# A change to a kernel

A Trainium2 kernel in raw Bass. Each change is traced through the code before it is run; then its result is given, and at the end why.

## The inputs

From the reference program:

~~~python
kernel_name = 'mk_hybrid_d1_jaxref_r8_9cba43'
~~~

The reference program's inputs, by name, type and shape:

~~~text
L0_attn_a_x: float32 [32, 256, 128]
L0_attn_a_Wq: float32 [128, 128]
L0_attn_a_Wk: float32 [128, 128]
L0_attn_a_Wv: float32 [128, 128]
L0_attn_a_Walpha: float32 [128, 16]
L0_attn_a_Wbeta: float32 [128, 16]
L0_attn_a_A_log: float32 [16]
L0_attn_a_dt_bias: float32 [16]
L0_attn_a_Wgate: float32 [128, 128]
L0_attn_a_Wout: float32 [128, 128]
L0_attn_a_rms_w: float32 [8]
L0_attn_b_W_qkv: float32 [128, 384]
L0_attn_b_W_q_lsr: float32 [16, 8, 32]
L0_attn_b_W_k_lsr: float32 [16, 8, 32]
L0_attn_b_lsr_core: float32 [16, 32]
L0_attn_b_W_o: float32 [128, 128]
L0_ffn_Wg: float32 [128, 8]
L0_ffn_W1: float32 [8, 128, 512]
L0_ffn_b1: float32 [8, 512]
L0_ffn_W2: float32 [8, 512, 128]
L0_ffn_b2: float32 [8, 128]
~~~

## The kernel

This version passes the check below. Parts that the changes do not touch are left out, as marked.

~~~python
import math
from contextlib import ExitStack
import concourse.bass as bass
from concourse import mybir
F32 = mybir.dt.float32
F16 = mybir.dt.float16
BF16 = mybir.dt.bfloat16
ALU = mybir.AluOpType
ACT = mybir.ActivationFunctionType
AX_X = mybir.AxisListType.X
P = 128
E = 128
H = 16
D = E // H
B = 32
T = 256
HG = 4
HL = H // HG
TC = 16
NC = T // TC
Q = 4
W = TC * B
SD = HL * D * D
LN_EPS = 1e-5
# ... lines 25 to 47 stand in the diff
    def __init__(self, nc):
        self.nc, self.stack, self.all = nc, ExitStack(), []
    def get(self, name):
        self.all.append(self.stack.enter_context(self.nc.semaphore(name)))
# ... lines 52 to 59 left out
def setup_masks(nc, ctx, ident, head_ones):
    masks = ctx.enter_context(nc.semaphore("masks"))
    with nc.Block() as block:
        @block.gpsimd
        def _(pool):
            pool.memset(ident[:, :], 0.0).then_inc(masks, 1)
            pool.memset(head_ones[:, :], 1.0).then_inc(masks, 1)
# ... lines 67 to 75 left out
def scan(nc, ctx, A, ident, head_ones, bank, folding, raw):
    with ExitStack() as tmp:
        def sb(name, shape, dt=F32):
            return tmp.enter_context(nc.sbuf_tensor(name, shape, dt))
        def sem(name):
            return ctx.enter_context(nc.semaphore(name))
        ps_t, ps_k, ps_q, ps_d, ps_a, ps_g, ps_n, ps_o = bank
        eps_ln = sb("eps_ln", [P, 1])
        eps_rms = sb("eps_rms", [P, 1])
        one = sb("one", [P, 1])
        floor, minus_floor = sb("floor", [P, 1]), sb("minus_floor", [P, 1])
        wout_rms = sb("wout_rms", [P, E])
        k_bias = sb("k_bias", [P, 1])
# ... lines 89 to 95 stand in the diff
        xres = [sb(f"xres{p}", [P, Q, E]) for p in range(2)]
        x1 = [sb(f"x1_{p}", [P, Q, E]) for p in range(2)]
# ... lines 98 to 117 stand in the diff
        decayed = sb("decayed", [P, SD])
        sq = sb("sq", [P, TC, SD])
        osq = sb("osq", [P, W])
        olog, orinv, ounit, oE, og = (sb(n, [P, W]) for n in ("olog", "orinv", "ounit", "oE", "og"))
        consts = sem("consts")
        weights = sem("weights")
        per_head = sem("per_head")
        out_weights = sem("out_weights")
        neg_a_exp = sem("neg_a_exp")
# ... lines 127 to 132 stand in the diff
        centered = sem("centered")
        prep_dve, post_dve, prep_act, post_act, prep_pe, post_pe, prep_pool, post_pool = (
            sem(n) for n in ("prep_dve", "post_dve", "prep_act", "post_act", "prep_pe", "post_pe",
                             "prep_pool", "post_pool"))
# ... lines 137 to 140 left out
        sq_ready = sem("sq_ready")
        def prep_at(names, c, name):
            return c * len(names) + names.index(name) + 1
# ... lines 144 to 150 left out
        def ahead(i, p):
            if isinstance(i, int) and i == NC // 2 - 1 and p:
                return None
            return (i, 1) if p == 0 else (i + 1, 0)
# ... lines 155 to 158 left out
        xc = A["x"].rearrange("b (c q l) e -> c l b q e", q=Q, l=4)
# ... lines 160 to 162 left out
        def _(sp):
            def load(i, p):
                c = 2 * i + p
                wait(sp, prep_pe, prep_at(PREP_PE, c - 2, "xT") if not (isinstance(c, int) and c < 2) else 0)
                for l in range(4):
                    sp.dma_start(xin[p][32 * l:32 * l + 32, :, :], xc[c, l]).then_inc(x_in[p], 16)
            def load_res(i, p):
                c = 2 * i + p
                wait(sp, post_pe, prep_at(POST_PE, c - 2, "out") if not (isinstance(c, int) and c < 2) else 0)
                for l in range(4):
                    sp.dma_start(xres[p][32 * l:32 * l + 32, :, :], xc[c, l]).then_inc(x_res[p], 16)
            def store(i, p):
                c = 2 * i + p
                sp.wait_ge(post_act, prep_at(POST_ACT, c, "x1"))
# ... lines 177 to 186 stand in the diff
            sp.dma_start(wout[:, :], A["Wout"]).then_inc(out_weights, 16)
            for hh in range(H):
                sp.dma_start(rmsw[D * hh:D * hh + D, :], A["rms_w"].rearrange("(p o) -> p o", o=1)).then_inc(out_weights, 16)
            def chunk(i, p):
                if i + 1 < NC // 2:
                    load(i + 1, p)
                if not (isinstance(i, int) and i == NC // 2 - 1 and p == 1):
# ... lines 194 to 204 left out
        @block.gpsimd
        def _(pool):
            pool.memset(wab[:, :], 0.0).then_inc(consts, 1)
            pool.memset(eps_ln[:, :], LN_EPS).then_inc(consts, 1)
# ... lines 209 to 214 stand in the diff
            pool.memset(floor[:, :], 1e-24 * float(2 ** LOG_SHIFT)).then_inc(consts, 1)
            pool.memset(minus_floor[:, :], -1e-24).then_inc(consts, 1)
            folding.constants(pool)
            def prep(name, i, p):
                c = 2 * i + p
                g = nc.gpsimd
                if name == "gate":
                    pool.wait_ge(prep_act, prep_at(PREP_ACT, c, "gate_rows"))
# ... lines 223 to 237 stand in the diff
                                          kS[p][:, :].rearrange("p (th i) -> p th i", i=D),
                                          mab[p][:, :, :].rearrange("p t h -> p (t h)").unsqueeze(2)
                                          .to_broadcast([P, TC * HL, D]), ALU.mult)
                ins.then_inc(prep_pool, 1)
            def post(name, i, p):
                c = 2 * i + p
                if name == "o_unit":
                    pool.wait_ge(post_act, prep_at(POST_ACT, c, "o_rinv"))
                    ins = nc.gpsimd.tensor_tensor(ounit[:, :], oE[:, :], orinv[:, :], ALU.mult)
                else:
                    pool.wait_ge(post_pool, prep_at(POST_POOL, c, "o_unit"))
                    if not (isinstance(c, int) and c == 0):
                        pool.wait_ge(post_pe, prep_at(POST_PE, c - 1, "out"))
                    ins = nc.gpsimd.tensor_tensor(og[:, :], ounit[:, :], gE[p][:, :], ALU.mult)
                ins.then_inc(post_pool, 1)
            for name in PREP_POOL:
                prep(name, 0, 0)
            def chunk(i, p):
                c = 2 * i + p
# ... lines 257 to 263 stand in the diff
                    nc.gpsimd.tensor_tensor(
                        sq[:, t, :].rearrange("p (h i j) -> p h i j", h=HL, i=D),
                        states[:, t, :].rearrange("p (h i j) -> p h i j", h=HL, i=D),
                        qb.to_broadcast([P, HL, D, D]), ALU.mult).then_inc(sq_ready, 1)
# ... lines 268 to 279 left out
        def _(pe):
            def turn(i, p):
                c = 2 * i + p
                pe.wait_ge(x_in[p], 64 * (i + 1))
                if c > 0:
                    pe.wait_ge(prep_dve, prep_at(PREP, c - 1, "ab_scan"))
                for q in range(Q):
                    ins = nc.tensor.transpose(ps_t[:, P * q:P * q + P], xin[p][:, q, :], ident[:, :])
                ins.then_inc(prep_pe, 1)
            def center_and_square(i, p):
                c = 2 * i + p
# ... lines 291 to 297 stand in the diff
                nc.tensor.matmul(ps_q[:, :], mean_ones[:, :], xsq[:, :], start=True, stop=True).then_inc(prep_pe, 1)
            def prep(i, p):
# ... lines 300 to 324 stand in the diff
                if n == 0 and behind(i, p):
                    pe.wait_ge(post_dve, c)
                pe.wait_ge(sq_ready, c * TC + (n + 1) * w)
# ... lines 328 to 332 left out
            def o_norm(i, p):
                c = 2 * i + p
                pe.wait_ge(post_act, prep_at(POST_ACT, c, "o_sq"))
                nc.tensor.matmul(ps_o[:, :], head_ones[:, :], osq[:, :], start=True, stop=True).then_inc(post_pe, 1)
            def out_proj(i, p):
                c = 2 * i + p
                pe.wait_ge(post_pool, prep_at(POST_POOL, c, "o_gated"))
                pe.wait_ge(post_act, prep_at(POST_ACT, c, "o_log"))
# ... lines 341 to 344 left out
                    ins = nc.tensor.matmul(ps_o[:, P * q:P * q + P], og[:, P * q:P * q + P], wout_rms[:, :],
                                           start=False, stop=(q == Q - 1))
                ins.then_inc(post_pe, 1)
# ... lines 348 to 356 stand in the diff
                if ahead(i, p):
                    center_and_square(*ahead(i, p))
                if behind(i, p):
                    o_sum(*behind(i, p), OQ - 1)
                if ahead(i, p):
                    prep(*ahead(i, p))
                if behind(i, p):
                    bi, bp = behind(i, p)
                    if not (isinstance(i, int) and i == 0):
# ... lines 366 to 374 stand in the diff
                    out_proj(*behind(i, p))
                o_sum(i, p, 2)
                if i + 1 < NC // 2:
# ... lines 378 to 381 left out
            pe.wait_ge(post_act, prep_at(POST_ACT, NC - 2, "x1"))
# ... lines 383 to 385 left out
            out_proj(NC // 2 - 1, 1)
        @block.scalar
        def _(act):
# ... lines 389 to 404 stand in the diff
                elif name == "x_sq":
                    need(prep_pe, PREP_PE, "xc")
                    ins = nc.scalar.activation(xsq[:, :], ps_k[:, :], ACT.Square)
                elif name == "x_log":
                    need(prep_pe, PREP_PE, "var")
                    ins = nc.scalar.activation(xlog[:, :], ps_q[:, :], ACT.Ln, bias=eps_ln[:, :])
                elif name == "x_rinv":
                    need(prep_act, PREP_ACT, "x_log")
# ... lines 413 to 422 left out
                elif name == "gate_exp":
                    need(prep_act, PREP_ACT, "gate_abs")
                    ins = nc.scalar.activation(gexp[:, :], gabs[:, :], ACT.Exp, scale=-1.0)
                elif name == "gate_ln":
                    need(prep_act, PREP_ACT, "gate_exp")
                    ins = nc.scalar.activation(gln[:, :], gexp[:, :], ACT.Ln, bias=one[:, :])
                elif name == "gate_sig":
                    need(prep_dve, PREP, "gate_log")
                    if not (isinstance(c, int) and c == 0):
                        act.wait_ge(prep_pool, prep_at(PREP_POOL, c - 1, "gate"))
# ... lines 433 to 457 stand in the diff
                ins.then_inc(prep_act, 1)
            def post(name, i, p):
                c = 2 * i + p
                if name == "o_sq":
                    act.wait_ge(post_dve, prep_at(POST, c, "o_rows"))
                    ins = nc.scalar.activation(osq[:, :], oE[:, :], ACT.Square)
                elif name == "o_log":
                    act.wait_ge(post_pe, prep_at(POST_PE, c, "o_norm"))
                    ins = nc.scalar.activation(olog[:, :], ps_o[:, :], ACT.Ln, scale=1.0 / D, bias=eps_rms[:, :])
                elif name == "x1":
                    act.wait_ge(post_pe, prep_at(POST_PE, c, "out"))
# ... lines 469 to 471 left out
                else:
                    act.wait_ge(post_act, prep_at(POST_ACT, c, "o_log"))
# ... lines 474 to 477 left out
            def chunk(i, p):
                c = 2 * i + p
                for t in range(TC):
                    wait(act, state_ready, c * TC + t)
                    if t == 0:
                        act.wait_ge(prep_act, prep_at(PREP_ACT, c, "alpha"))
# ... lines 484 to 492 left out
                    if ahead(i, p):
                        for name in PREP_ACT:
                            if PREP_ACT_STEP[name] == t:
                                prep(name, *ahead(i, p))
            run_chunks(act, chunk)
            for name in POST_ACT:
# ... lines 499 to 505 stand in the diff
                def need(what):
                    dve.wait_ge(prep_dve, prep_at(PREP, c, what))
                def act_did(what):
                    dve.wait_ge(prep_act, prep_at(PREP_ACT, c, what))
                def pe_did(what):
                    dve.wait_ge(prep_pe, prep_at(PREP_PE, c, what))
                aview = aS[:, :].rearrange("p (t r) -> p t r", t=TC)
                def hl(x):
                    return x.unsqueeze(1).to_broadcast([P, TC, HL])
                v = nc.vector
                if name == "xn":
                    act_did("x_rinv")
                    ins = v.tensor_tensor(xn[:, :], ps_k[:, :], xrinv[:, :], ALU.mult)
                elif name == "v_scan":
                    pe_did("v")
                    ins = v.transpose(vS[:, :], ps_n[:, :])
# ... lines 522 to 550 stand in the diff
                elif name == "beta_den":
                    act_did("beta_exp")
                    ins = v.tensor_scalar(eb1[:, :, :], eb[:, :, :], -1.0, -1.0, ALU.mult, ALU.add)
                elif name == "minus_beta":
# ... lines 555 to 561 stand in the diff
                elif name == "u_rec":
                    need("u_plus_2")
                    ins = v.reciprocal(urec[:, :, :], u2[:, :, :])
                elif name == "s":
                    need("u_rec")
                    ins = v.tensor_tensor(s1[:, :, :], u[:, :, :], urec[:, :, :], ALU.mult)
                elif name == "s2":
# ... lines 569 to 581 left out
                elif name == "dt":
                    need("log1p")
                    ins = v.scalar_tensor_tensor(dtt[:, :, :], poly[:, :, :], 2.0, zp[:, :, :], ALU.mult, ALU.add)
                elif name == "decay_log":
                    need("dt")
                    ins = v.tensor_tensor(dlog[:, :, :], dtt[:, :, :], hl(neg_a[:, :]), ALU.mult)
                ins.then_inc(prep_dve, 1)
            def post(name, i, p):
                c = 2 * i + p
                dve.wait_ge(o_sums, OQ * (c + 1))
# ... lines 592 to 602 stand in the diff
            nc.vector.tensor_scalar(wout_rms[:, :], wout[:, :], rmsw[:, 0:1], None, ALU.mult).then_inc(wout_ready, 1)
            LINKS = 3
            def chunk(i, p):
                c = 2 * i + p
# ... lines 607 to 616 left out
                for t in range(TC):
# ... lines 618 to 623 left out
                    wait(dve, state_ready, c * TC + t)
                    if t == 0:
                        dve.wait_ge(prep_pool, prep_at(PREP_POOL, c, "k_scaled"))
                    v.tensor_tensor(prod[p][:, t, :, 0:D].rearrange("p (h i) j -> p h i j", h=HL), hij(prev),
                                    kabS[p][:, 32 * t:32 * t + 32].rearrange("p (h j) -> p h j", h=HL).unsqueeze(2)
                                    .to_broadcast([P, HL, D, D]), ALU.mult).then_inc(chain, 1)
                    side(4 * t)
                    dve.wait_ge(chain, base + 1)
                    v.tensor_reduce(delta, prod[p][:, t, :, :], AX_X, ALU.add).then_inc(chain, 1)
                    side(4 * t + 1)
                    dve.wait_ge(chain, base + 2)
                    v.tensor_tensor(hij(outer),
                                    delta.rearrange("p (h i) -> p h i", h=HL).unsqueeze(3)
                                    .to_broadcast([P, HL, D, D]), kt, ALU.mult).then_inc(chain, 1)
                    side(4 * t + 2)
                    dve.wait_ge(chain, base + 3)
                    dve.wait_ge(decay_ready, c * TC + t + 1)
                    if behind(i, p) and t % (TC // OQ) == 0:
                        dve.wait_ge(sq_ready, (c - 1) * TC + t + TC // OQ)
                    v.tensor_tensor(states[:, t, :], decayed[:, :], outer, ALU.add).then_inc(state_ready, 1)
# ... lines 644 to 651 left out
FC = F // P
NT = B * T // P
BS = 256
# ... lines 655 to 658 left out
TQ = 8
# ... lines 660 to 662 left out
SPLIT = 8.0
HSPLIT = 4.0
class Experts:
    def __init__(self, sb, sem):
        self.w1 = [sb(f"w1_{n}", [P, NX, FC, P], F16) for n in "hl"]
        self.w2 = [sb(f"w2_{n}", [P, NX, FC, P], F16) for n in "hl"]
# ... lines 669 to 677 left out
        self.before = sb("before", [P, P], F16)
# ... lines 679 to 689 left out
        self.A = A
# ... lines 691 to 696 left out
def setup_experts(nc, ctx, sb, open_block, A, X, early, ident, bank):
    def sem(name):
        return ctx.enter_context(nc.semaphore(name))
# ... lines 700 to 704 left out
        sem(n) for n in ("small_in", "b2_in", "high", "low", "masked", "iotas", "copied", "turned"))
    block = open_block()
    @block.sync
    def _(sp):
        sp.dma_start(X.wgate[:, :], A["Wg"]).then_inc(small_in, 16)
        sp.dma_start(biases[:, :], A["b1"].rearrange("e (c p) -> (e c) p", c=FC)).then_inc(small_in, 16)
        sp.dma_start(X.b2[:, :, :].rearrange("p e d -> p (e d)"),
                     A["b2"].rearrange("e d -> (e d)").partition_broadcast(P)).then_inc(b2_in, 16)
# ... lines 713 to 734 left out
    def _(act):
        for k, w in enumerate((X.w1, X.w2)):
            act.wait_ge(raw_in[k], 16)
            nc.scalar.activation(w[0][:, :, :, :].rearrange("p e c d -> p (e c d)"),
                                 raw[k][:, :, :].rearrange("p e f -> p (e f)"), ACT.Copy,
                                 scale=2.0 ** SPLIT).then_inc(high, 1)
# ... lines 741 to 769 left out
def ffn(nc, ctx, A, X, ident, bank, name, src, dst=None, early=None):
    with ExitStack() as tmp:
        def sb(n, shape, dt=F32):
            return tmp.enter_context(nc.sbuf_tensor(f"{name}_{n}", shape, dt))
        def sem(n):
            return own.get(f"{name}_{n}")
        own = Semaphores(nc)
        x_all = sb("x_all", [P, NT, E])
        xn = [sb(f"xn{p}", [P, Q, E]) for p in range(2)]
# ... lines 779 to 782 left out
        xT = [sb(f"xT{p}", [P, W]) for p in range(2)]
# ... lines 784 to 805 left out
        hh, hl = ([sb(f"{n}{p}", [P, FC, BS], F16) for p in range(2)] for n in ("hh", "hl"))
# ... lines 807 to 820 left out
        fetched, before = X.fetched, 32 * (NB // AHEAD) * X.calls
# ... lines 822 to 912 left out
        def _(pe):
# ... lines 914 to 938 left out
            nc.tensor.matmul(bank[3][:, :], X.before[:, :], mk, start=True, stop=True).then_inc(sums, 1)
            nc.tensor.matmul(bank[4][:, :], X.all16[:, :], mk, start=True, stop=True).then_inc(sums, 1)
# ... lines 941 to 1001 left out
        def _(act):
            nc.scalar.preload_act_table_set("natural_log_exp_and_others")
            act.wait_ge(eps_set, 2)
            def norm(i, p):
                g = 2 * i + p
                act.wait_ge(aggr, g + 1)
                nc.scalar.activation(lnv[p][:, :], mv[p][:, :, 1], ACT.Ln, bias=eps[:, :]).then_inc(rstd_s, 1)
                act.wait_ge(rstd_s, 2 * g + 1)
                nc.scalar.activation(rstd[p][:, :], lnv[p][:, :], ACT.Exp, scale=-0.5).then_inc(rstd_s, 1)
            def copy(i, p):
# ... lines 1012 to 1015 left out
                nc.scalar.activation(xT[p][:, :], bank[6 * p][:, :], ACT.Copy).then_inc(xTr, 1)
                act.wait_ge(xnr, g + 1)
                nc.scalar.dma_start(normt[g], xn[p][:, :, :]).then_inc(xn_kept[p], 16)
# ... lines 1019 to 1025 left out
            nc.scalar.activation(ex[:, :], d[:, :], ACT.Exp).then_inc(ex_s, 1)
            def is_tile(u):
                if u >= OH:
                    act.wait_ge(counted, u - OH + 1)
                for q in ACT_TILES:
                    t = u * TQ + q
                    ins = nc.scalar.activation(isa[u % OH][:, q, 1, :], X.slot_tile[:, :], ACT.Abs,
                                               scale=X.nth[:, t:t + 1], bias=minus_tile[:, t:t + 1])
                ins.then_inc(far, 1)
                act.wait_ge(far, u + 1)
                for q in ACT_TILES:
                    t = u * TQ + q
                    ins = nc.scalar.activation(isa[u % OH][:, q, 0, :], isa[u % OH][:, q, 1, :], ACT.Relu,
                                               scale=-1.0, bias=X.nth[:, t:t + 1])
# ... lines 1040 to 1042 left out
            def rows(i, p):
# ... lines 1044 to 1048 left out
                nc.scalar.activation(isa[u % OH][:, :, 1, :], isa[u % OH][:, :, 0, :], ACT.Copy, scale=X.row[:, :]).then_inc(rowed, 1)
# ... lines 1050 to 1058 left out
            def relu(i, p, e):
# ... lines 1060 to 1062 left out
                for c in range(FC):
                    act.wait_ge(h_ps, FC * j + c // 2 * 2 + 2)
                    nc.scalar.activation(h32[b][:, c, :], bank[2 + 2 * b + c // 2][:, BS * (c % 2):BS * (c % 2) + BS],
                                         ACT.Relu, bias=X.b1[:, bass.ds(e, 1), c],
                                         scale=2.0 ** (HSPLIT - SPLIT)).then_inc(h_relu, 1)
# ... lines 1068 to 1085 left out
        def _(dve):
# ... lines 1087 to 1148 left out
            dve.wait_ge(sums, 2)
# ... lines 1150 to 1174 left out
            def onehot(i, p):
# ... lines 1176 to 1178 left out
                for q in range(TQ):
                    at = bass.ds(u * TQ + q, 1)
# ... lines 1181 to 1227 left out
            def rows(i, p, e):
# ... lines 1229 to 1232 left out
                v.scalar_tensor_tensor(ys[p][:, :, :], bank[6 + b][:, 0:BS].rearrange("p (r d) -> p r d", d=P),
                                       2.0 ** (-HSPLIT - SPLIT), X.b2[:, bass.ds(e, 1), :].to_broadcast([P, BR, P]),
                                       ALU.mult, ALU.add).then_inc(ys_s, 1)
# ... lines 1236 to 1263 left out
TB = T // P
# ... lines 1265 to 1270 left out
        self.wq = [sb(f"wq_{n}", [P, HG, P], F16) for n in "hl"]
        self.wk = [sb(f"wk_{n}", [P, HG, P], F16) for n in "hl"]
        self.wv = [sb(f"wv_{n}", [P, P], F16) for n in "hl"]
# ... lines 1274 to 1276 left out
        self.k_bias = sb("k_const", [P, 1])
# ... lines 1278 to 1281 left out
class Folding:
    def __init__(self, nc, ctx, tmp, A, X, ident, head_ones, bank):
        def sb(name, shape, dt=F32):
            return tmp.enter_context(nc.sbuf_tensor(name, shape, dt, side="right"))
        def sem(name):
            return ctx.enter_context(nc.semaphore(name))
        self.nc, self.A, self.X, self.ident, self.head_ones = nc, A, X, ident, head_ones
# ... lines 1289 to 1305 left out
    def loads(self, sp):
        A = self.A
# ... lines 1308 to 1311 left out
        for h in range(H):
            sp.dma_start(self.core[D * h:D * h + D, :], A["core"][h, :].partition_broadcast(D)).then_inc(self.loaded, 16)
# ... lines 1314 to 1362 left out
    def queries(self, dve):
# ... lines 1364 to 1373 left out
        v.tensor_tensor(self.fold[:, :], self.ps_core[:, 0:P], self.head_ones[:, :], ALU.mult).then_inc(self.folded, 1)
# ... lines 1375 to 1408 left out
def attention(nc, ctx, A, X, experts, ident, bank, src, mid, dst):
    with ExitStack() as tmp:
        def sb(n, shape, dt=F32):
            return tmp.enter_context(nc.sbuf_tensor(f"att_{n}", shape, dt))
        def sem(n):
            return own.get(f"att_{n}")
# ... lines 1415 to 1423 left out
        xn = sb("xn", [P, TB, E])
# ... lines 1425 to 1457 left out
        def at(names, b, name):
# ... lines 1459 to 1489 left out
        def _(sp):
# ... lines 1491 to 1497 left out
            def load_res(i, p):
                b = NBUF * i + p
                if not under(b, 2):
                    sp.wait_ge(tail_dve, at(TAIL_DVE, b - 2, "out"))
# ... lines 1502 to 1513 left out
            def place(i, p, n):
                b = NBUF * i + p
                sp.wait_ge(maxi_dve, at(MAXI, b, f"rows{n}"))
# ... lines 1517 to 1519 left out
            def store(i, p):
                b = NBUF * i + p
                sp.wait_ge(tail_dve, at(TAIL_DVE, b, "out"))
# ... lines 1523 to 1605 left out
        def _(pe):
            mm = nc.tensor.matmul
            def front(i, p):
                b = NBUF * i + p
                xn_written(pe, b)
                if not under(b, 2):
                    pe.wait_ge(maxi_dve, at(MAXI, b - 2, "rows0"))
# ... lines 1613 to 1615 left out
            def proj(name, i, p):
# ... lines 1617 to 1621 left out
                elif name == "q23":
                    if not under(b, 2):
                        pe.wait_ge(maxi_dve, at(MAXI, b - 2, "rows1"))
# ... lines 1625 to 1638 left out
            def s_pass(i, p, h):
# ... lines 1640 to 1649 left out
                mm(ps[:, P:3 * P].rearrange("p (a n) -> p a n", a=2), X.identb[:, :],
                   X.mask_ts[:, :].unsqueeze(1).to_broadcast([P, 2, P]), start=False, stop=True).then_inc(s_ps, 1)
            def turn_max(i, p, n):
                b = NBUF * i + p
                maxima_split(pe, b, n)
                if n == 0:
# ... lines 1656 to 1659 left out
                    else:
                        pe.wait_ge(tail_dve, at(TAIL_DVE, b - 2, "out"))
                elif later(i, p, 1):
                    pe.wait_ge(proj_dve, proj_at(b + 1, "v"))
                else:
                    pe.wait_ge(maxi_dve, at(MAXI, b - 1, "rows1"))
# ... lines 1666 to 1686 left out
            def pv(i, p, h):
                b = NBUF * i + p
                pe.wait_ge(low_done, b * H + h + 1)
                if h == 0:
                    pe.wait_ge(proj_dve, proj_at(b, "v"))
                    if not under(b, 2):
                        pe.wait_ge(tail_dve, at(TAIL_DVE, b - 2, "yn"))
# ... lines 1694 to 1700 left out
            def tail_turn(i, p):
                b = NBUF * i + p
                pe.wait_ge(tail_dve, at(TAIL_DVE, b, "yn"))
                if later(i, p, 3):
                    pe.wait_ge(proj_dve, proj_at(b + 3, "q01"))
                elif later(i, p, 1):
                    pe.wait_ge(maxi_dve, at(MAXI, b + 1, "rows0"))
                else:
                    pe.wait_ge(tail_dve, at(TAIL_DVE, b - 1, "out"))
# ... lines 1710 to 1759 left out
        def _(act):
# ... lines 1761 to 1763 left out
            def front(name, i, p):
# ... lines 1765 to 1768 left out
                elif name == "rstd":
                    act.wait_ge(front_act, at(FRONT_ACT, b, "rstd_log"))
# ... lines 1771 to 1792 left out
            def exps(i, p, h):
# ... lines 1794 to 1797 left out
                a(p32[:, h % RP, :], ps_st[h % 2][:, 0:SW], ACT.Exp, scale=2.0 ** (-2 * AS)).then_inc(exp_done, 1)
                if not (under(b, 1) and h < RP):
                    act.wait_ge(pv_done, b * H + h - RP + 1)
                a(ph[:, h % RP, :], ps_st[h % 2][:, 0:SW], ACT.Exp, scale=2.0 ** (-2 * AS)).then_inc(high_done, 1)
# ... lines 1802 to 2002 left out
def build(nc, A):
    with ExitStack() as ctx:
        def sb(name, shape, dt=F32):
            return ctx.enter_context(nc.sbuf_tensor(name, shape, dt))
        def sem(name):
            return ctx.enter_context(nc.semaphore(name))
        bank = [ctx.enter_context(nc.psum_tensor(f"bank{k}", [P, 512], F32)) for k in range(8)]
        ident = sb("ident", [P, P])
        head_ones = sb("head_ones", [P, P])
# ... lines 2012 to 2028 left out
def kernel(**inputs):
# ... lines 2030 to 2033 left out
    arrays, A = {}, {}
    for name, long_name in INPUTS.items():
        a = np.ascontiguousarray(inputs[long_name])
        arrays[f"in_{name}"] = a
        A[name] = nc.dram_tensor(f"in_{name}", a.shape, mybir.dt.from_np(a.dtype), kind="ExternalInput").ap()
    for name in ("x1", "x2", "x3"):
        A[name] = nc.dram_tensor(name, (B, T, E), F32).ap()
    A["normed"] = nc.dram_tensor("normed", (B * T, E), F32).ap()
    A["slots"] = nc.dram_tensor("slots", (NS, E), F32).ap()
    A["out"] = nc.dram_tensor("out", (B, T, E), F32, kind="ExternalOutput").ap()
# ... lines 2044 to 2046 left out
~~~

## The check

Each version is built for the chip and then run in the instruction-level simulator with its race detector on. The run must end, and the outputs must be finite and agree with the reference within bounds. A version can fail by a data race, a semaphore race, a deadlock, NaN or inf, wrong values, a read of memory that it has not written, or a refusal by the build. The simulator fills memory that was never written with NaN and refuses most reads of bytes that still belong to an earlier tile.

## Change 1, to the kernel above

~~~diff
--- before.py
+++ after.py
@@ -25,23 +25,21 @@
 RMS_EPS = 1e-6
 LOG_SHIFT = 20
 PREP_SLOT = dict(
-    xn=16,
-    ab_scan=24, z=25, minus_z=26, minus_abs_z=27, z_pos=29, v_scan=28, u_plus_2=33, u_rec=34, beta_den=35, minus_beta=36,
-    s=37, s2=38, h15=39, h13=41, h11=42, h9=43, k_unit=44, h7=45, h5=46, h3=47, k_scan=48, log1p=49, dt=50,
-    decay_log=51, gate_log=52, q_unit=56, q_scan=60)
+    xn=16, v_scan=22, k_scan=24, q_scan=28, ab_scan=32, z_pos=33, u_plus_2=36, u_rec=37, beta_den=38, minus_beta=39,
+    s=40, s2=41, h15=42, h13=43, h11=44, h9=45, h7=46, h5=47, h3=48, log1p=49, dt=50, decay_log=51, gate_log=52)
 PREP = sorted(PREP_SLOT, key=PREP_SLOT.get)
 POST = ["o_rows"]
 POST_SLOT = dict(o_rows=20)
-PREP_ACT_STEP = dict(xT=0, x_sq=1, x_log=2, x_rinv=3, k_sq=5, q_sq=6, u=7, beta_exp=7, k_relu=8, k_log=9, k_rinv=10,
-                     gate_abs=10, gate_exp=11, q_relu=11, gate_ln=12, q_log=12, q_rinv=13, alpha=13, gate_sig=14, gate_rows=15)
+PREP_ACT_STEP = dict(xT=0, x_sq=1, x_log=2, x_rinv=3, k_sq=5, q_sq=6, z_abs=8, u=8, beta_exp=8, n_relu=9, n_log=9,
+                     k_rinv=9, q_rinv=9, gate_abs=10, gate_exp=11, gate_ln=12, alpha=13, gate_sig=14, gate_rows=15)
 PREP_ACT = list(PREP_ACT_STEP)
 POST_ACT_STEP = dict(o_sq=5, o_log=8, o_rinv=9, x1=14)
 POST_ACT = list(POST_ACT_STEP)
-PREP_POOL_STEP = dict(beta_v=11, minus_alpha_beta=14, k_scaled=14, gate=15)
+PREP_POOL_STEP = dict(beta_k=11, beta_kk=11, beta_v=12, q_scaled=13, minus_alpha_beta=14, k_scaled=14, gate=15)
 PREP_POOL = list(PREP_POOL_STEP)
 POST_POOL_STEP = dict(o_unit=9, o_gated=10)
 POST_POOL = list(POST_POOL_STEP)
-PREP_PE = ["xT", "xc", "var", "ab", "v", "k", "q", "g", "k_norm", "q_norm"]
+PREP_PE = ["xT", "xc", "var", "v", "k", "q", "ab", "g"]
 POST_PE = ["o_norm", "out"]
 OQ = 4
 class Semaphores:
@@ -89,7 +87,10 @@
         q_bias = sb("q_bias", [P, 1])
         wk, wq, wv, wg, wab, wout = (sb(n, [P, E]) for n in ("wk", "wq", "wv", "wg", "wab", "wout"))
         rmsw = sb("rmsw", [P, 1])
-        dt_bias = sb("dt_bias", [P, HL])
+        dt_row = sb("dt_row", [1, P])
+        ones_row = sb("ones_row", [1, W])
+        pick_k = sb("pick_k", [P, P])
+        pick_q = sb("pick_q", [P, P])
         a_log = sb("a_log", [P, HL])
         neg_a = sb("neg_a", [P, HL])
         xin = [sb(f"xin{p}", [P, Q, E]) for p in range(2)]
@@ -98,20 +99,21 @@
         center = sb("center", [P, P])
         mean_ones = sb("mean_ones", [P, P])
         xT, xsq, xlog, xrinv, xn = (sb(n, [P, W]) for n in ("xT", "xsq", "xlog", "xrinv", "xn"))
-        ksq, qsq, klog, qlog, krinv, qrinv, kE, qE, aS = (
-            sb(n, [P, W]) for n in ("ksq", "qsq", "klog", "qlog", "krinv", "qrinv", "kE", "qE", "aS"))
+        ksq, qsq, aS, qR = (sb(n, [P, W]) for n in ("ksq", "qsq", "aS", "qR"))
+        sums, slog = (sb(n, [P, TC, 2 * HL]) for n in ("sums", "slog"))
+        krinv, qrinv, bk, bkk = (sb(n, [P, TC, HL]) for n in ("krinv", "qrinv", "bk", "bkk"))
         vS = sb("vS", [P, W])
         kS, qS, gE = ([sb(f"{n}{p}", [P, W]) for p in range(2)] for n in ("kS", "qS", "gE"))
         gabs, gexp, gln, glog, gsig, gR = (sb(n, [P, W]) for n in ("gabs", "gexp", "gln", "glog", "gsig", "gR"))
         kabS = [sb(f"kabS{p}", [P, W]) for p in range(2)]
-        (z, nab, u, u2, s1, s2, zp, dlog, eb, eb1, mbeta) = (
-            sb(n, [P, TC, HL]) for n in ("z", "nab", "u", "u2", "s1", "s2", "zp", "dlog", "eb", "eb1", "mbeta"))
+        (zabs, u, u2, s1, s2, zp, dlog, eb, eb1, mbeta) = (
+            sb(n, [P, TC, HL]) for n in ("zabs", "u", "u2", "s1", "s2", "zp", "dlog", "eb", "eb1", "mbeta"))
         def held(at):
             return ps_d[:, at:at + TC * HL].rearrange("p (t h) -> p t h", h=HL)
         delta = ps_d[:, 0:HL * D]
         outer = ps_d[:, HL * D:HL * D + SD]
         poly, polyb, urec = (held(HL * D + SD + n * TC * HL) for n in range(3))
-        nz, dtt = urec, polyb
+        dtt = polyb
         alpha, mab = ([sb(f"{n}{p}", [P, TC, HL]) for p in range(2)] for n in ("alpha", "mab"))
         states = sb("states", [P, TC, SD])
         prod = [sb(f"prod{p}", [P, TC, HL * D, D + 1]) for p in range(2)]
@@ -127,6 +129,7 @@
         neg_a_ready = sem("neg_a_ready")
         wout_ready = sem("wout_ready")
         wv_negated = sem("wv_negated")
+        picked = sem("picked")
         x_in = [sem(f"x_in{p}") for p in range(2)]
         x_res = [sem(f"x_res{p}") for p in range(2)]
         x1_out = [sem(f"x1_out{p}") for p in range(2)]
@@ -177,10 +180,12 @@
                 for l in range(4):
                     sp.dma_start(x1c[c, l], x1[p][32 * l:32 * l + 32, :, :]).then_inc(x1_out[p], 16)
             load(0, 0)
-            sp.wait_ge(consts, 1)
+            sp.wait_ge(consts, 14)
             wabv = wab[:, :].rearrange("p (g r) -> p g r", g=HG)
             sp.dma_start(wabv[:, :, 0:HL], A["Walpha"].rearrange("e (g r) -> e g r", g=HG)).then_inc(weights, 16)
             sp.dma_start(wabv[:, :, HL:2 * HL], A["Wbeta"].rearrange("e (g r) -> e g r", g=HG)).then_inc(weights, 16)
+            sp.dma_start(dt_row[0:1, :].rearrange("o (g r) -> o g r", g=HG)[:, :, 0:HL],
+                         A["dt_bias"].rearrange("(o g h) -> o g h", o=1, g=HG)).then_inc(weights, 16)
             for dst, src in ((wk, "Wk"), (wq, "Wq"), (wv, "Wv"), (wg, "Wgate")):
                 sp.dma_start(dst[:, :], A[src]).then_inc(weights, 16)
             load(0, 1)
@@ -209,6 +214,10 @@
             pool.memset(mean_ones[:, :], 1.0 / E).then_inc(consts, 1)
             pool.memset(eps_rms[:, :], RMS_EPS).then_inc(consts, 1)
             pool.memset(one[:, :], 1.0).then_inc(consts, 1)
+            pool.memset(dt_row[:, :], 0.0).then_inc(consts, 1)
+            pool.memset(ones_row[:, :], 1.0).then_inc(consts, 1)
+            pool.memset(pick_k[:, :], 0.0).then_inc(consts, 1)
+            pool.memset(pick_q[:, :], 0.0).then_inc(consts, 1)
             pool.memset(k_bias[:, :], 0.5 * LOG_SHIFT * math.log(2.0)).then_inc(consts, 1)
             pool.memset(q_bias[:, :], 0.5 * LOG_SHIFT * math.log(2.0) - 0.5 * math.log(D)).then_inc(consts, 1)
             pool.memset(states[:, TC - 1, :], 0.0).then_inc(consts, 1)
@@ -223,15 +232,29 @@
                     if not (isinstance(c, int) and c < 2):
                         pool.wait_ge(post_pool, prep_at(POST_POOL, c - 2, "o_gated"))
                     ins = g.tensor_tensor(gE[p][:, :], gR[:, :], gsig[:, :], ALU.mult)
+                elif name == "beta_k":
+                    pool.wait_ge(prep_dve, prep_at(PREP, c, "minus_beta"))
+                    pool.wait_ge(prep_act, prep_at(PREP_ACT, c, "q_rinv"))
+                    ins = g.tensor_tensor(bk[:, :, :], mbeta[:, :, :], krinv[:, :, :], ALU.mult)
+                elif name == "beta_kk":
+                    pool.wait_ge(prep_pool, prep_at(PREP_POOL, c, "beta_k"))
+                    ins = g.tensor_tensor(bkk[:, :, :], bk[:, :, :], krinv[:, :, :], ALU.mult)
+                elif name == "q_scaled":
+                    pool.wait_ge(prep_dve, prep_at(PREP, c, "q_scan"))
+                    ins = g.tensor_tensor(qS[p][:, :].rearrange("p (th i) -> p th i", i=D),
+                                          qR[:, :].rearrange("p (th i) -> p th i", i=D),
+                                          qrinv[:, :, :].rearrange("p t h -> p (t h)").unsqueeze(2)
+                                          .to_broadcast([P, TC * HL, D]), ALU.mult)
                 elif name == "beta_v":
-                    pool.wait_ge(prep_dve, prep_at(PREP, c, "minus_beta"))
+                    pool.wait_ge(prep_pool, prep_at(PREP_POOL, c, "beta_k"))
                     ins = g.tensor_tensor(prod[p][:, :, :, D].rearrange("p t (h i) -> p (t h) i", i=D),
                                           vS[:, :].rearrange("p (th i) -> p th i", i=D),
-                                          mbeta[:, :, :].rearrange("p t h -> p (t h)").unsqueeze(2)
+                                          bk[:, :, :].rearrange("p t h -> p (t h)").unsqueeze(2)
                                           .to_broadcast([P, TC * HL, D]), ALU.mult)
                 elif name == "minus_alpha_beta":
                     pool.wait_ge(prep_act, prep_at(PREP_ACT, c, "alpha"))
-                    ins = g.tensor_tensor(mab[p][:, :, :], alpha[p][:, :, :], mbeta[:, :, :], ALU.mult)
+                    pool.wait_ge(prep_pool, prep_at(PREP_POOL, c, "beta_kk"))
+                    ins = g.tensor_tensor(mab[p][:, :, :], alpha[p][:, :, :], bkk[:, :, :], ALU.mult)
                 else:
                     pool.wait_ge(prep_pool, prep_at(PREP_POOL, c, "minus_alpha_beta"))
                     ins = g.tensor_tensor(kabS[p][:, :].rearrange("p (th i) -> p th i", i=D),
@@ -257,7 +280,7 @@
                 for t in range(TC):
                     pool.wait_ge(state_ready, c * TC + t + 1)
                     if t == 0:
-                        pool.wait_ge(prep_dve, prep_at(PREP, c, "q_scan"))
+                        pool.wait_ge(prep_pool, prep_at(PREP_POOL, c, "q_scaled"))
                     if t % (TC // OQ) == 0 and behind(i, p):
                         pool.wait_ge(o_sums, OQ * (c - 1) + t // (TC // OQ) + 1)
                     qb = qS[p][:, 32 * t:32 * t + 32].rearrange("p (h j) -> p h j", h=HL).unsqueeze(2)
@@ -291,7 +314,7 @@
                 if c == 0:
                     pe.wait_ge(centered, 1)
                 else:
-                    pe.wait_ge(prep_dve, prep_at(PREP, c - 1, "q_unit"))
+                    pe.wait_ge(prep_dve, prep_at(PREP, c - 1, "q_scan"))
                 pe.wait_ge(prep_act, prep_at(PREP_ACT, c, "xT"))
                 nc.tensor.matmul(ps_k[:, :], center[:, :], xT[:, :], start=True, stop=True).then_inc(prep_pe, 1)
                 pe.wait_ge(prep_act, prep_at(PREP_ACT, c, "x_sq"))
@@ -300,25 +323,22 @@
                 c = 2 * i + p
                 pe.wait_ge(prep_dve, prep_at(PREP, c, "xn"))
                 if isinstance(c, int) and c == 0:
-                    pe.wait_ge(weights, 16 * 6)
-                nc.tensor.matmul(ps_t[:, :], wab[:, :], xn[:, :], start=True, stop=True).then_inc(prep_pe, 1)
-                if c == 0:
+                    pe.wait_ge(weights, 16 * 7)
                     pe.wait_ge(wv_negated, 1)
-                else:
-                    pe.wait_ge(prep_act, prep_at(PREP_ACT, c - 1, "q_relu"))
                 for w, ps in ((wv, ps_n), (wk, ps_k), (wq, ps_q)):
                     nc.tensor.matmul(ps[:, :], w[:, :], xn[:, :], start=True, stop=True).then_inc(prep_pe, 1)
             def gates(i, p):
                 nc.tensor.matmul(ps_g[:, :], wg[:, :], xn[:, :], start=True, stop=True).then_inc(prep_pe, 1)
-            def k_norm(i, p):
+            def decays_and_norms(i, p):
                 c = 2 * i + p
+                if c == 0:
+                    pe.wait_ge(picked, 2)
+                nc.tensor.matmul(ps_t[:, :], wab[:, :], xn[:, :], start=True, stop=False)
+                nc.tensor.matmul(ps_t[:, :], dt_row[:, :], ones_row[:, :], start=False, stop=False)
                 pe.wait_ge(prep_act, prep_at(PREP_ACT, c, "k_sq"))
-                pe.wait_ge(prep_dve, prep_at(PREP, c, "v_scan"))
-                nc.tensor.matmul(ps_n[:, :], head_ones[:, :], ksq[:, :], start=True, stop=True).then_inc(prep_pe, 1)
-            def q_norm(i, p):
-                c = 2 * i + p
-                pe.wait_ge(prep_act, prep_at(PREP_ACT, c, "k_relu"))
-                nc.tensor.matmul(ps_n[:, :], head_ones[:, :], qsq[:, :], start=True, stop=True).then_inc(prep_pe, 1)
+                nc.tensor.matmul(ps_t[:, :], pick_k[:, :], ksq[:, :], start=False, stop=False)
+                pe.wait_ge(prep_act, prep_at(PREP_ACT, c, "q_sq"))
+                nc.tensor.matmul(ps_t[:, :], pick_q[:, :], qsq[:, :], start=False, stop=True).then_inc(prep_pe, 1)
             def o_sum(i, p, n):
                 c = 2 * i + p
                 w = TC // OQ
@@ -348,9 +368,8 @@
             turn(0, 0)
             center_and_square(0, 0)
             prep(0, 0)
+            decays_and_norms(0, 0)
             gates(0, 0)
-            k_norm(0, 0)
-            q_norm(0, 0)
             turn(0, 1)
             pe.wait_ge(wout_ready, 1)
             def chunk(i, p):
@@ -366,9 +385,8 @@
                         pe.wait_ge(post_act, prep_at(POST_ACT, 2 * bi + bp - 1, "x1"))
                     o_norm(bi, bp)
                 if ahead(i, p):
+                    decays_and_norms(*ahead(i, p))
                     gates(*ahead(i, p))
-                    k_norm(*ahead(i, p))
-                    q_norm(*ahead(i, p))
                 o_sum(i, p, 0)
                 o_sum(i, p, 1)
                 if behind(i, p):
@@ -389,16 +407,15 @@
             for g in range(HG):
                 nc.scalar.dma_start(a_log[32 * g:32 * g + 32, :],
                                     A["A_log"][HL * g:HL * g + HL].partition_broadcast(32)).then_inc(per_head, 16)
-                nc.scalar.dma_start(dt_bias[32 * g:32 * g + 32, :],
-                                    A["dt_bias"][HL * g:HL * g + HL].partition_broadcast(32)).then_inc(per_head, 16)
-            act.wait_ge(consts, 10)
+            act.wait_ge(consts, 14)
             nc.scalar.preload_act_table_set("natural_log_exp_and_others")
-            act.wait_ge(per_head, 16 * 2 * HG)
+            act.wait_ge(per_head, 16 * HG)
             nc.scalar.activation(neg_a[:, :], a_log[:, :], ACT.Exp).then_inc(neg_a_exp, 1)
             def prep(name, i, p):
                 c = 2 * i + p
                 def need(s, names, what):
                     act.wait_ge(s, prep_at(names, c, what))
+                aview = aS[:, :].rearrange("p (t r) -> p t r", t=TC)
                 if name == "xT":
                     need(prep_pe, PREP_PE, "xT")
                     ins = nc.scalar.activation(xT[:, :], ps_t[:, :], ACT.Copy)
@@ -433,25 +450,25 @@
                     ins = nc.scalar.activation(gsig[:, :], glog[:, :], ACT.Exp)
                 elif name == "gate_rows":
                     ins = nc.scalar.activation(gR[:, :], ps_g[:, :], ACT.Copy)
-                elif name in ("k_relu", "q_relu"):
-                    need(prep_pe, PREP_PE, name[0] + "_norm")
-                    dst = ksq if name[0] == "k" else qsq
-                    ins = nc.scalar.activation(dst[:, :], ps_n[:, :], ACT.Relu, bias=minus_floor[:, :])
-                elif name in ("k_log", "q_log"):
-                    need(prep_act, PREP_ACT, name[0] + "_relu")
-                    src, dst = (ksq, klog) if name[0] == "k" else (qsq, qlog)
-                    ins = nc.scalar.activation(dst[:, :], src[:, :], ACT.Ln, scale=float(2 ** LOG_SHIFT), bias=floor[:, :])
+                elif name == "n_relu":
+                    need(prep_dve, PREP, "ab_scan")
+                    ins = nc.scalar.activation(sums[:, :, :], aview[:, :, 2 * HL:4 * HL], ACT.Relu, bias=minus_floor[:, :])
+                elif name == "n_log":
+                    need(prep_act, PREP_ACT, "n_relu")
+                    ins = nc.scalar.activation(slog[:, :, :], sums[:, :, :], ACT.Ln, scale=float(2 ** LOG_SHIFT), bias=floor[:, :])
                 elif name in ("k_rinv", "q_rinv"):
-                    need(prep_act, PREP_ACT, name[0] + "_log")
-                    src, dst, bias = (klog, krinv, k_bias) if name[0] == "k" else (qlog, qrinv, q_bias)
-                    ins = nc.scalar.activation(dst[:, :], src[:, :], ACT.Exp, scale=-0.5, bias=bias[:, :])
+                    need(prep_act, PREP_ACT, "n_log")
+                    at, dst, bias = (0, krinv, k_bias) if name[0] == "k" else (HL, qrinv, q_bias)
+                    ins = nc.scalar.activation(dst[:, :, :], slog[:, :, at:at + HL], ACT.Exp, scale=-0.5, bias=bias[:, :])
+                elif name == "z_abs":
+                    need(prep_dve, PREP, "ab_scan")
+                    ins = nc.scalar.activation(zabs[:, :, :], aview[:, :, 0:HL], ACT.Abs)
                 elif name == "u":
-                    need(prep_dve, PREP, "minus_abs_z")
-                    ins = nc.scalar.activation(u[:, :, :], nab[:, :, :], ACT.Exp)
+                    need(prep_act, PREP_ACT, "z_abs")
+                    ins = nc.scalar.activation(u[:, :, :], zabs[:, :, :], ACT.Exp, scale=-1.0)
                 elif name == "beta_exp":
                     need(prep_dve, PREP, "ab_scan")
-                    zb = aS[:, :].rearrange("p (t r) -> p t r", t=TC)[:, :, HL:2 * HL]
-                    ins = nc.scalar.activation(eb[:, :, :], zb, ACT.Exp, scale=-1.0)
+                    ins = nc.scalar.activation(eb[:, :, :], aview[:, :, HL:2 * HL], ACT.Exp, scale=-1.0)
                 elif name == "alpha":
                     need(prep_dve, PREP, "decay_log")
                     ins = nc.scalar.activation(alpha[p][:, :, :], dlog[:, :, :], ACT.Exp)
@@ -499,7 +516,11 @@
                 post(name, NC // 2 - 1, 1)
         @block.vector
         def _(dve):
-            dve.wait_ge(consts, 10)
+            dve.wait_ge(consts, 14)
+            for n, pick in enumerate((pick_k, pick_q)):
+                at = 2 * HL + n * HL
+                nc.vector.tensor_copy(pick[:, :].rearrange("p (g r) -> p g r", g=HG)[:, :, at:at + HL],
+                                      head_ones[:, :].rearrange("p (g h d) -> p g h d", g=HG, h=HL)[:, :, :, 0]).then_inc(picked, 1)
             nc.vector.tensor_scalar(center[:, :], ident[:, :], -1.0 / E, None, ALU.add).then_inc(centered, 1)
             def prep(name, i, p):
                 c = 2 * i + p
@@ -522,29 +543,12 @@
                 elif name == "ab_scan":
                     pe_did("ab")
                     ins = v.transpose(aS[:, :], ps_t[:, :])
-                elif name == "z":
-                    need("ab_scan")
-                    ins = v.tensor_tensor(z[:, :, :], aview[:, :, 0:HL], hl(dt_bias[:, :]), ALU.add)
-                elif name == "minus_z":
-                    need("z")
-                    ins = v.tensor_scalar(nz[:, :, :], z[:, :, :], -1.0, None, ALU.mult)
-                elif name == "minus_abs_z":
-                    need("minus_z")
-                    ins = v.tensor_tensor(nab[:, :, :], z[:, :, :], nz[:, :, :], ALU.min)
-                elif name == "k_unit":
-                    act_did("k_rinv")
-                    ins = v.tensor_tensor(kE[:, :], ps_k[:, :], krinv[:, :], ALU.mult)
                 elif name == "k_scan":
-                    need("k_unit")
-                    ins = v.transpose(kS[p][:, :], kE[:, :])
-                elif name == "q_unit":
-                    act_did("q_rinv")
-                    ins = v.tensor_tensor(qE[:, :], ps_q[:, :], qrinv[:, :], ALU.mult)
+                    pe_did("k")
+                    ins = v.transpose(kS[p][:, :], ps_k[:, :])
                 elif name == "q_scan":
-                    need("q_unit")
-                    if not (isinstance(c, int) and c < 2):
-                        dve.wait_ge(sq_ready, (c - 1) * TC)
-                    ins = v.transpose(qS[p][:, :], qE[:, :])
+                    pe_did("q")
+                    ins = v.transpose(qR[:, :], ps_q[:, :])
                 elif name == "gate_log":
                     act_did("gate_ln")
                     ins = v.scalar_tensor_tensor(glog[:, :], ps_g[:, :], 0.0, gln[:, :], ALU.min, ALU.subtract)
@@ -555,7 +559,8 @@
                     need("beta_den")
                     ins = v.reciprocal(mbeta[:, :, :], eb1[:, :, :])
                 elif name == "z_pos":
-                    ins = v.tensor_scalar(zp[:, :, :], z[:, :, :], 0.0, None, ALU.max)
+                    need("ab_scan")
+                    ins = v.tensor_scalar(zp[:, :, :], aview[:, :, 0:HL], 0.0, None, ALU.max)
                 elif name == "u_plus_2":
                     act_did("u")
                     ins = v.tensor_scalar(u2[:, :, :], u[:, :, :], 2.0, None, ALU.add)
@@ -592,11 +597,11 @@
                 nc.vector.transpose(oE[:, :], ps_a[:, :]).then_inc(post_dve, 1)
             for name in PREP:
                 if name == "ab_scan":
-                    dve.wait_ge(per_head, 16 * 2 * HG)
+                    dve.wait_ge(per_head, 16 * HG)
                     dve.wait_ge(neg_a_exp, 1)
                     nc.vector.tensor_scalar(neg_a[:, :], neg_a[:, :], -1.0, None, ALU.mult).then_inc(neg_a_ready, 1)
                     dve.wait_ge(neg_a_ready, 1)
-                    dve.wait_ge(weights, 16 * 6)
+                    dve.wait_ge(weights, 16 * 7)
                     nc.vector.tensor_scalar(wv[:, :], wv[:, :], -1.0, None, ALU.mult).then_inc(wv_negated, 1)
                 prep(name, 0, 0)
             dve.wait_ge(out_weights, 16 * (1 + H))
~~~

### Trace

1. The hunks, in order.
- Slot tables: `PREP` becomes xn, v_scan, k_scan, q_scan, ab_scan, z_pos, ...; `PREP_ACT`, `PREP_POOL` and `PREP_PE` are renamed and reordered, the last being xT, xc, var, v, k, q, ab, g.
- Buffers: `dt_bias` out; `dt_row`, `ones_row`, `pick_k`, `pick_q` in.
- Buffers: full-width `klog`, `qlog`, `krinv`, `qrinv`, `kE`, `qE` out; `qR`, `sums`, `slog`, small `krinv`/`qrinv`, `bk`, `bkk`, `zabs` in; `z`, `nab`, `nz` out.
- New semaphore `picked`.
- SP: `consts` wait 1 to 14; one more DMA on `weights`.
- Pool: four memsets; `beta_k`, `beta_kk`, `q_scaled` new; `beta_v` and `minus_alpha_beta` use `bk`, `bkk`; the `sq` loop waits on `q_scaled`.
- PE: `center_and_square` waits on `q_scan`; `prep` loses the `ab` matmul; `decays_and_norms` issues four matmuls into `ps_t`; `k_norm` and `q_norm` go.
- ACT: `per_head` count halves; `n_relu`, `n_log`, rinv, `z_abs`, `u`, `beta_exp` read `aS` or its descendants.
- DVE: two pick copies; transposes straight from `ps_k` and `ps_q`; `z_pos` from `aS`; prologue counts 16*HG and 16*7.

2. `consts` count. Pool increments: wab, eps_ln, mean_ones, eps_rms, one, dt_row, ones_row, pick_k, pick_q, k_bias, q_bias, states, floor, minus_floor. That is 14, matching every `wait_ge(consts, 14)`. The four new buffers are therefore filled before SP, ACT and DVE go on.

3. `weights` count. Walpha, Wbeta, dt_row, then wk, wq, wv, wg: 7 DMAs, 16 each, 112. Both `16 * 7` waits ask for the full total, so no partial count stands for one DMA. `per_head` now gets one DMA per g, four in all, 64 = 16*HG. Both agree.

4. Operand shapes. `dt_row[:, :]` is [1, 128] and `ones_row` [1, 512]: a matmul with one contraction row and 128 output rows into `ps_t`, 512 fp32, one bank. `pick` destination is [128, 4, 4] at columns 8..11 or 12..15 of each 32-group; the source `head_ones` viewed (g h d) at d = 0 is [128, 4, 4]. `wab` columns 0..7 of each group hold alpha and beta, so the pick columns do not collide with them. After the 32x32 transposes `aview` columns 8..15 hold k and q sums, which `aview[:, :, 2 * HL:4 * HL]` reads as [128, 16, 8], the shape of `sums`. Legal. SBUF shrinks, since six 2 KiB rows leave and `qR` and `ones_row` add two, with the rest under 1 KiB each.

5. Accumulation in `ps_t`. The first matmul has start=True over all 128 rows and 512 columns, the next three start=False. The Trainium skill's PSUM page says the first clears the written bits over its bank and quadrants and the rest add. The outputs cover the same region. Closed.

6. Prologue on PE, c = 0. `turn(0, 0)` brings `prep_pe` to 1. `center_and_square(0, 0)` waits `centered` (DVE gives it before its prep loop) and ACT's xT and x_sq, then raises `prep_pe` to 2 and 3. `prep(0, 0)` waits `prep_dve` >= 1 for xn, then:
`pe.wait_ge(weights, 16 * 7)`
`pe.wait_ge(wv_negated, 1)`
Only after that come the v, k, q matmuls, raising `prep_pe` to 4, 5, 6. Formerly the `ab` matmul stood before the `wv_negated` wait. Who raises `wv_negated`, and when?

7. Prologue on DVE. The loop is `for name in PREP:` with `if name == "ab_scan":` guarding the negation `nc.vector.tensor_scalar(wv[:, :], wv[:, :], -1.0, ...).then_inc(wv_negated, 1)`, followed by `prep(name, 0, 0)`. By slot the first names are xn (16), v_scan (22), k_scan (24), q_scan (28), ab_scan (32).
- Trip 1, xn: waits x_rinv, reads `ps_k`, `prep_dve` becomes 1.
- Trip 2, v_scan: the name is not "ab_scan", so the guarded block is skipped. `prep` runs `pe_did("v")`, that is `dve.wait_ge(prep_pe, prep_at(PREP_PE, 0, "v"))`; "v" has index 3 and c = 0, so the value is 4.
- Trip 5, ab_scan, would be the first to issue the negation.

8. Could `prep_pe` reach 4 without the v matmul? Its increments before that point on PE are xT, xc, var, three in all; `decays_and_norms`, `gates` and `turn(0, 1)` are later in the same program. ACT, Pool and SP raise other semaphores in the lines printed. So `prep_pe` stays at 3 while PE sits at `wv_negated` >= 1.

9. Could `wv_negated` rise otherwise? The printed lines hold one increment of it, in the guarded block. The hunk shows the DVE prologue from `consts` and the picks, through `centered`, to the loop; no earlier negation appears. DVE waits for PE at value 4 and PE waits for DVE's later instruction: a two-engine cycle with no schedule that breaks it. In the earlier version ab_scan (24) preceded v_scan (28), so the guarded block ran directly after xn; the new slots moved it behind v_scan, k_scan and q_scan.

10. Remaining places, briefly. Later chunks: `ps_t` of c is written by `ab` after xn of c, and xT's read of `ps_t` precedes xn through the x_sq and x_rinv chain. `turn` for the next chunk waits on ab_scan. `ps_k` is rewritten by xc after q_scan of c - 1, which follows k_scan in the DVE order; ACT's k_sq and q_sq reads are covered by the wait on xT of c, later on ACT's count than both.

11. `qR` reuse: q_scan of c + 1 overwrites what `q_scaled` of c reads on Pool. DVE waits at t = 0 of chunk c for `k_scaled`, two places after `q_scaled` in `PREP_POOL`, so the read is finished. Closed by `dve.wait_ge(prep_pool, prep_at(PREP_POOL, c, "k_scaled"))`.

12. Anything earlier than the stall? Before it, memsets, loads, picks, `centered`, the turn, the centring matmuls, ACT's steps through x_rinv and xn run, among others. The pick copies read `head_ones`, built in the earlier block with its own semaphore, and write after the memsets through `consts`. No unordered pair shows there, and each operand is legal.

13. Weighing. The steady-state orderings examined hold, and counts agree. The certain fault is the prologue: DVE stops in v_scan at `prep_pe` >= 4, PE stops at `wv_negated` >= 1, on every schedule. It is met before DVE's or PE's chunk loop begins. The forecast is a deadlock.

Verdict before the run: it deadlocks (chance of passing: 2 in 100).

### Result

The version deadlocked.

~~~text
DeadlockException: Deadlock detected!
simulate(): machine quiescent with 52 timeline(s) still parked — deadlock:
  core 0 I-119: parked on SemWait { wait: SyncWait { sync_type: semaphore, id: 132, ant_name: Some("prep_pe"), wait_mode: sem_ge_imm, wait_value: Some(9), wait_reg: None }, receive_overhead_ns: 0 }
  core 0 I-1343: parked on SemWait { wait: SyncWait { sync_type: semaphore, id: 119, ant_name: Some("wv_negated"), wait_mode: sem_ge_imm, wait_value: Some(1), wait_reg: None }, receive_overhead_ns: 29 }
  core 0 I-2478: parked on SemWait { wait: SyncWait { sync_type: semaphore, id: 132, ant_name: Some("prep_pe"), wait_mode: sem_ge_imm, wait_value: Some(5), wait_reg: None }, receive_overhead_ns: 8 }
[cut]
~~~

## Trying a fix

Steps 7 to 9 found this: I-1343 is PE at `wv_negated` >= 1; DVE's wait at 4 is cut. The waits at 5 and 9 fit ACT's `k_sq` and SP's `load(1, 1)`. The negation must precede `v_scan`, so its guard moves there.

~~~diff
--- before.py
+++ after.py
@@ -597,5 +597,5 @@
                 nc.vector.transpose(oE[:, :], ps_a[:, :]).then_inc(post_dve, 1)
             for name in PREP:
-                if name == "ab_scan":
+                if name == "v_scan":
                     dve.wait_ge(per_head, 16 * HG)
                     dve.wait_ge(neg_a_exp, 1)
~~~

DVE now negates `wv` right after `xn`. Its waits there, on `per_head`, `neg_a_exp` and `weights`, need only loads and ACT's opening instructions, so PE can pass and bring `prep_pe` to 4. No count or space changes, and `neg_a` is still ready before `decay_log`. The remaining risk is a second fault in the rewritten normalisation or the steady-state chunks, including lines left out; the printed orderings look closed. Chance of passing: 86 in 100.

The patched version failed with a data race.

~~~text
PsumBankConflict: PSUM bank conflict (core 0): Activation READ(bank1) and the earlier DVE READ(bank1) both use PSUM bank 1, partitions 0-31, and nothing orders them: the earlier instruction is DVE instruction #8 and engine Activation is only synchronized with DVE instructions through #6. Two engines may not access one 2048-byte PSUM bank within the same 32-partition quadrant at the same time, reads included and whether or not their bytes overlap (here partitions 0-127 on DVE and 0-127 on Activation): the bank is one single-ported RAM per partition and the hardware does not arbitrate. On trn2 the NEFF runs to completion and NRT reports TRAINIUM_NC_ERROR_TYPE_PSUM_COLLISION (NRT_EXEC_COMPLETED_WITH_ERR, code 1004), a colliding read can return corrupted data and a colliding Activation or DVE write is mostly dropped; measured for every pairing of a PE write, an Activation read or write and a DVE read or write in one block, clean across quadrants and across banks. Order the two with a semaphore wait, or put them on different banks. (neuron-cc's scheduler fences such pairs, in a pass conco
~~~

### A second try, on top of the first

The first cause held and that fault is gone; a PSUM conflict that it hid now shows. DVE issues two pick copies, `centered`, `xn`, the `neg_a` and `wv` negations, `v_scan` and, as #8, `k_scan`. ACT is ordered only through #6, by way of `wv_negated` and PE, so bank 1 is likely `ps_k`, and the other reader ACT's `k_sq`, whose body is left out. The change made `k_scan` read `ps_k` after only `pe_did("k")`; formerly `k_unit` waited for `k_rinv`, later than `k_sq`. `q_scan` and `q_sq` have the same gap on `ps_q`. A repair must order each pair. DVE waits for ACT, since the squares stand at steps 5 and 6 and the scans at slots 24 and 28, inside steps 6 and 7.

~~~diff
--- before.py
+++ after.py
@@ -546,7 +546,9 @@
                 elif name == "k_scan":
                     pe_did("k")
+                    act_did("k_sq")
                     ins = v.transpose(kS[p][:, :], ps_k[:, :])
                 elif name == "q_scan":
                     pe_did("q")
+                    act_did("q_sq")
                     ins = v.transpose(qR[:, :], ps_q[:, :])
                 elif name == "gate_log":
~~~

Each scan now starts after the square that reads its bank. The next chunk's ACT reads of both banks follow PE's wait for `q_scan`. No cycle appears: the squares need PE's k and q products, which need `xn` and `wv_negated`, both earlier on DVE. On `ps_g` the reads are already chained through `gate_ln` and `gate_sig`. The remaining risk lies in left-out lines and in later stages that have not yet run, such as the picked norms. Chance of passing: 86 in 100.

The patched version passed the check.

The last run bears out both repairs on the simulator, with outputs in bounds; nothing was run on a chip. The patch cures both faults and keeps the change. It gives up the overlap of each scan with the square on its bank, an overlap that the bank rule forbids. That `k_sq` reads `ps_k` rests on left-out lines and step 10. The `q_sq` wait was not tested alone. The kept `pe_did` waits are likely redundant.

## Why change 1 failed

The deadlock's rule comes from the code: each engine runs its program in order, and two engines stop for good when each waits for an increment behind the other's wait. Before the change, ab_scan (24) stood before v_scan (28), so the negation of `wv` came in time. A chip would hang too, as the Trainium skill's page on debugging hangs says of unsatisfiable waits; not run there.

The second fault has its own rule, from the skill's PSUM page: ScalarE and VectorE may not access one bank in the same quadrant at the same time, even when both only read. A common wait on the matmul orders both readers after the write, but not against each other. Before the change `k_unit` and `q_unit` read those banks only after `act_did("k_rinv")` and `act_did("q_rinv")`, and the rinv steps come after the squares in ACT's order. The transposes that replaced them waited only for the matmuls.

The trace in hindsight. The forecast of a deadlock was right, and steps 7 to 9 decided it.

Step 10 is incomplete: it follows the rewriting of `ps_k` from chunk to chunk, but not the two readers within one chunk, k_scan on DVE and k_sq on ACT. `ps_q` has the same pair, q_scan and q_sq. Step 13 therefore calls sound only the orderings that were examined. The deadlock came first and hid the bank conflict, which the first try's run showed; with the waits on both squares the patched version passed.

To carry over. When a slot table that sorts an engine's program is reordered, find every one-time block keyed to a name in that table, and check that its increment still precedes the engine's first wait on work that needs it. When an operation is moved to read PSUM directly, check also that every other engine's access to that bank in the same quadrants, read or write, is ordered against it.
